# A change to a kernel

A Trainium2 kernel in raw Bass. Each change is traced through the code before it is run; then its result is given, and at the end why.

## The inputs

From the reference program:

~~~python
kernel_name = 'mk_conv_seq_d1_conv_nchw256_4bc06a'
_drawn_inputs = setup_inputs
def setup_inputs(seed: int = 0):
    np.random.seed(seed)
    _w = jnp.asarray
    def _rec_inputs():
        import jax
        import jax.numpy as jnp
        _gk = jax.random.key(seed)
        x = 7.22e-05 + 1 * jax.random.normal(jax.random.fold_in(_gk, 1), (32, 256, 32, 32), jnp.float32)
        return x
    x = _rec_inputs()
    def _L0_conv_setup():
        import jax, jax.numpy as jnp
        import numpy as np
        T_FRAME = 8
        BN_EPS = 1e-05
        def _conv1x1(x_flat, w, b):
            return jnp.einsum('oc,ncp->nop', w, x_flat) + b[None, :, None]
        key = jax.random.key(seed)
        ks = jax.random.split(key, 9)
        N, C, H, W = (32, 256, 32, 32)
        scale = 1.0 / np.sqrt(C)
        return {'x': jax.random.normal(ks[0], (N, C, H, W), dtype=jnp.float32), 'w1': jax.random.normal(ks[1], (C, C), dtype=jnp.float32) * scale, 'b1': jax.random.normal(ks[2], (C,), dtype=jnp.float32) * 0.01, 'w2': jax.random.normal(ks[3], (C, C), dtype=jnp.float32) * scale, 'b2': jax.random.normal(ks[4], (C,), dtype=jnp.float32) * 0.01, 'w0': jax.random.normal(ks[5], (C, C), dtype=jnp.float32) * scale, 'b0': jax.random.normal(ks[6], (C,), dtype=jnp.float32) * 0.01, 'gamma': jax.random.normal(ks[7], (C,), dtype=jnp.float32) * 0.1 + 1.0, 'beta': jax.random.normal(ks[8], (C,), dtype=jnp.float32) * 0.01}
    _L0_conv_all = _L0_conv_setup()
    _L0_conv_in = {k: v for k, v in _L0_conv_all.items() if k in ('w1', 'b1', 'w2', 'b2', 'w0', 'b0', 'gamma', 'beta', )}
    del _L0_conv_all
    return {
        "x": x,
        "L0_conv_w1": _L0_conv_in["w1"],
        "L0_conv_b1": _L0_conv_in["b1"],
        "L0_conv_w2": _L0_conv_in["w2"],
        "L0_conv_b2": _L0_conv_in["b2"],
        "L0_conv_w0": _L0_conv_in["w0"],
        "L0_conv_b0": _L0_conv_in["b0"],
        "L0_conv_gamma": _L0_conv_in["gamma"],
        "L0_conv_beta": _L0_conv_in["beta"],
    }
def setup_inputs(seed=0):
    import zlib
    import numpy as np
    out = dict(_drawn_inputs(seed))
    spreads = {}
    factors = {'L0_conv_b1': 8.0, 'L0_conv_b2': 8.0, 'L0_conv_b0': 8.0, 'L0_conv_beta': 8.0}
    for name, (base, spread) in spreads.items():
        noise = np.random.default_rng([zlib.crc32(name.encode()), seed]).standard_normal(out[name].shape)
        drawn = base * np.exp(spread * noise) if base else spread * noise
        out[name] = jnp.asarray(drawn.astype(out[name].dtype))
    for name, factor in factors.items():
        out[name] = (out[name] * factor).astype(out[name].dtype)
    return out
~~~

## The kernel

This version passes the check below. Parts that the changes do not touch are left out, as marked.

~~~python
from contextlib import ExitStack
import numpy as np
import concourse.bass as bass
from concourse import mybir
from concourse.alu_op_type import AluOpType as ALU
ACT = mybir.ActivationFunctionType
F32 = mybir.dt.float32
F32R = mybir.dt.float32r
AX_X = mybir.AxisListType.X
P = 128
T = 8
SBUF_START = 16640
EPS = 1e-5
# ... lines 14 to 49 stand in the diff
    step, eighth = divmod(k - LAG, STRIPS)
    return step, eighth // 4, eighth % 4 // 2, eighth % 2 == 1
def out_tiles(k):
    step, half, m, _ = out_quarter(k)
    if step == 0:
        return [(f, 4 * half + 2 * m + f) for f in range(2)]
    if step > 0:
        return [(step + 1, 4 * (step + 1) + 2 * half + m)]
    return [(T - 1, 4 * (T - 1) + 2 * half + m - N_OUT)]
def conv_attention_norm(nc, x, w1, b1, w2, b2, w0, b0, gamma, beta, out):
    N, C, H, W = x.shape
    HW = H * W
    VIDEOS = N // T
    assert C == 2 * P and HW == STRIPS * P and N % T == 0
    SCALE = float(C) ** -0.5
    CW = C + 2
    HALF = HW // 2
    x_d = x.rearrange("n (c p) h w -> n p c (h w)", p=P)
    out_d = out.rearrange("n (c p) h w -> n p c (h w)", p=P)
    attended_d = nc.dram_tensor("attended", (N, P, 2, HW), F32, kind="Internal").ap()
    with ExitStack() as ctx:
        def sem(name):
            return ctx.enter_context(nc.semaphore(name))
        places = {}
        top = [SBUF_START]
        def sb(name, shape, dt, at=None):
            size = int(np.prod(shape[1:])) * 4
            places[name] = top[0] if at is None else at
            if at is None:
                top[0] += -(-size // 32) * 32
            return nc.alloc_sbuf_tensor_at(name, shape, dt, offset=places[name])
        def psum(name, shape):
            return ctx.enter_context(nc.psum_tensor(name, shape, F32))
        stats = sb("stats", [P, 2, 2 * N, 6], F32)
        gamma_c = sb("gamma_c", [P, 2], F32)
        beta_c = sb("beta_c", [P, 2], F32)
        weights_loaded = sem("weights_loaded")
        ident_zero = sem("ident_zero")
        ident_ready = sem("ident_ready")
        prep_mm = sem("prep_mm")
        prep_hi = sem("prep_hi")
        prep_ready = sem("prep_ready")
        x_loaded = sem("x_loaded")
        x_hi = sem("x_hi")
        x_split = sem("x_split")
        scores_done = sem("scores_done")
        max_done = sem("max_done")
        shift_done = sem("shift_done")
# ... lines 98 to 111 stand in the diff
        out_copied = sem("out_copied")
        stats_done = sem("stats_done")
        out_stored = [sem(f"out_stored{i}") for i in range(STAGES)]
# ... lines 115 to 130 stand in the diff
        ident = sb("ident", [P, P], F32)
        r_all = sb("r_all", [P, T, STRIPS], F32)
        negmax = sb("negmax", [P, 2], F32)
        shift = sb("shift", [P, 2], F32)
        total = sb("total", [P, 2], F32)
        inverse = sb("inverse", [P, 2], F32)
        xh, xl = xs[:, :, 0], xs[:, :, 1]
# ... lines 138 to 148 stand in the diff
        pairs = [sb(f"pair{i}", [P, 2, 2, HW], F32, at=places[name] + k * FRAME) for i, (name, k) in enumerate(homes)]
        moments = sb("moments", [P, 2, 2], F32)
        varied = sb("varied", [P, 2], F32)
        root = sb("root", [P, 2], F32)
        guess = sb("guess", [P, 2], F32)
        error = sb("error", [P, 2], F32)
        gain = sb("gain", [P, 2], F32)
        offset = sb("offset", [P, 2], F32)
        chain = sem("chain")
        var_ready = sem("var_ready")
        root_ready = sem("root_ready")
        affine_ready = sem("affine_ready")
        pair_loaded = [sem(f"pair_loaded{i}") for i in range(RING)]
# ... lines 162 to 170 stand in the diff
            @block.gpsimd
            def _(pool):
                nc.gpsimd.memset(ident[:], 0.0).then_inc(ident_zero, 1)
# ... lines 174 to 200 stand in the diff
                            n = v * T + (frame if tile >= 0 else frame - T)
# ... lines 202 to 207 stand in the diff
                    for k in range(HEAD, SLOTS):
                        slot(v, k)
                    for k in range(HEAD):
# ... lines 211 to 222 stand in the diff
                        slot(end, k, last=True)
                    else:
                        slot(VIDEOS, k - SLOTS, tail=True)
# ... lines 226 to 233 stand in the diff
                with sp_.Fori(1, ROUNDS) as g:
                    for i in range(RING):
                        sp_.wait_ge(pair_stored[i], 16 * g)
                        load_pair(g * RING + i, i)
            @block.tensor
            def _(pe):
                def product(outs, weights, movings, start=True, stop=True):
                    n = len(weights)
                    for c, (w_hi, w_lo) in enumerate(weights):
                        for w, part in ((w_hi, 0), (w_hi, 1), (w_lo, 0)):
                            for h, o in enumerate(outs):
                                mm = nc.tensor.matmul(o, w, movings[c][h][part],
# ... lines 246 to 252 stand in the diff
                        nc.tensor.matmul(sp[0][:, i, 0:C], w1_s[:, o, span(i, i + 1)], w2_s[:, o, :],
                                         start=o == 0, stop=o == 1)
                for i in range(2):
                    for o in range(2):
                        nc.tensor.transpose(sp[1][:, i, span(o, o + 1)], w0_s[:, o, span(i, i + 1)], ident[:])
                for at, (w, b) in enumerate(((w2_s, b1_c), (w1_s, b2_c))):
                    for m in range(2):
                        for o in range(2):
                            nc.tensor.matmul(op[0][:, 2 * at + m:2 * at + m + 1], w[:, o, span(m, m + 1)],
                                             b[:, o:o + 1], start=o == 0, stop=o == 1)
                for o in range(2):
# ... lines 264 to 285 stand in the diff
                    halves = [slice(h * HALF, (h + 1) * HALF) for h in range(2)]
                    product([sp[BUFFER["scores", k]][:, h, :] for h in range(2)],
                            [(zh[:, c, a], zl[:, c, a]) for c in range(2)],
                            [[(xh[:, key, c, s], xl[:, key, c, s]) for s in halves] for c in range(2)]
                            ).then_inc(scores_done, 1)
                def make_z(v, frame):
# ... lines 292 to 301 stand in the diff
                                [(mh[:, c, span(m, m + 1)], ml[:, c, span(m, m + 1)]) for c in range(2)],
                                [[(xh[:, q, c, s], xl[:, q, c, s]) for s in halves] for c in range(2)]
                                ).then_inc(z_done, 1)
                def make_values(v, frame):
# ... lines 306 to 317 stand in the diff
                            mm = product([sp[BUFFER["values", index]][:, i, 0:CW]],
# ... lines 319 to 331 stand in the diff
                        if not second:
                            if m == 0:
                                pe.wait_ge(turned_split, nth(v, N_STRIP, STRIPS * step + 4 * half + 3))
                                pe.wait_ge(values_split, nth(v, N_VAL, 4 * (step + 1) + 3 if step >= 0 else -1))
# ... lines 336 to 363 stand in the diff
                    for k in range(HEAD, SLOTS):
                        slot(v, k)
                    for k in range(HEAD):
# ... lines 367 to 391 stand in the diff
                        act.wait_ge(z_done, nth(v, N_Z, index + m))
# ... lines 393 to 403 stand in the diff
                            if not (isinstance(v, int) and nth(v, N_OUT, tile - STAGES) <= 0):
# ... lines 405 to 439 stand in the diff
                    for k in range(HEAD, SLOTS):
                        slot(v, k)
                    for k in range(HEAD):
# ... lines 443 to 450 stand in the diff
                act.wait_ge(affine_ready, 1)
                def scale(n, i, g):
                    act.wait_ge(pair_loaded[i], 32 * (g + 1))
                    for c in range(2):
                        nc.scalar.activation(pairs[i][:, 0, c, :], pairs[i][:, 0, c, :], ACT.Identity,
                                             bias=offset[:, c:c + 1], scale=gain[:, c:c + 1]).then_inc(pair_scaled, 1)
# ... lines 457 to 463 left out
                with act.Fori(1, ROUNDS) as g:
                    for i in range(RING):
                        store(g * RING + i - 1, (i - 1) % RING)
                        scale(g * RING + i, i, g)
                store(N - 1, RING - 1)
                for i in range(RING):
                    act.wait_ge(pair_stored[i], 16 * ROUNDS)
            @block.vector
# ... lines 472 to 483 stand in the diff
                for j in range(2):
                    nc.vector.scalar_tensor_tensor(out=wvl[:, j, C:C + 1], in0=op[0][:, 2 + j:3 + j], scalar=SCALE,
                                                   in1=wvh[:, j, C:C + 1].bitcast(F32), op0=ALU.mult, op1=ALU.subtract)
                nc.vector.scalar_tensor_tensor(out=ml[:], in0=sp[0][:, :, 0:C], scalar=SCALE, in1=mh[:].bitcast(F32),
                                               op0=ALU.mult, op1=ALU.subtract)
                nc.vector.tensor_tensor(wvl[:, :, 0:C], sp[1][:, :, 0:C], wvh[:, :, 0:C].bitcast(F32),
                                        ALU.subtract).then_inc(prep_ready, 1)
# ... lines 491 to 517 stand in the diff
                        nc.vector.scalar_tensor_tensor(
# ... lines 519 to 529 stand in the diff
                        for frame, tile in out_tiles(k):
                            n = (v * T + (frame if tile >= 0 else frame - T)) * 2 + half
                            dve.wait_ge(out_copied, nth(v, N_OUT, tile))
                            nc.vector.bn_stats(stats[:, m, n, :], stage[:, tile % STAGES, :]).then_inc(stats_done, 1)
                def slot(v, k, first=False, last=False):
                    step, strip = divmod(k, STRIPS)
                    two = slice(k % 2, k % 2 + 1)
                    r = r_all[:, step, strip:strip + 1]
# ... lines 538 to 569 stand in the diff
                    for k in range(HEAD, SLOTS):
                        slot(v, k)
                    for k in range(HEAD):
# ... lines 573 to 579 stand in the diff
                def link(ins):
                    links[0] += 1
                    ins.then_inc(chain, 1)
                    dve.wait_ge(chain, links[0])
                dve.wait_ge(stats_done, VIDEOS * N_OUT)
                for c in range(2):
                    link(nc.vector.bn_aggr(moments[:, c, :], stats[:, c, :, :].rearrange("p n s -> p (n s)")))
                nc.vector.tensor_scalar(varied[:], moments[:, :, 1], EPS, None, ALU.add).then_inc(var_ready, 1)
                dve.wait_ge(root_ready, 1)
                link(nc.vector.reciprocal(guess[:], root[:]))
                for _ in range(2):
                    link(nc.vector.tensor_tensor(error[:], guess[:], guess[:], ALU.mult))
                    link(nc.vector.tensor_tensor(error[:], error[:], varied[:], ALU.mult))
                    link(nc.vector.tensor_scalar(error[:], error[:], -0.5, 1.5, ALU.mult, ALU.add))
                    link(nc.vector.tensor_tensor(guess[:], guess[:], error[:], ALU.mult))
                link(nc.vector.tensor_tensor(gain[:], guess[:], gamma_c[:], ALU.mult))
                link(nc.vector.tensor_tensor(error[:], gain[:], moments[:, :, 0], ALU.mult))
                nc.vector.tensor_tensor(offset[:], beta_c[:], error[:], ALU.subtract).then_inc(affine_ready, 1)
                with dve.Fori(0, ROUNDS) as g:
                    for i in range(RING):
                        for c in range(2):
                            dve.wait_ge(pair_scaled, 2 * (g * RING + i) + c + 1)
                            nc.vector.tensor_tensor(pairs[i][:, 0, c, :], pairs[i][:, 0, c, :], pairs[i][:, 1, c, :],
                                                    ALU.add).then_inc(pair_summed, 1)
# ... lines 604 to 620 left out
~~~

## The check

Each version is built for the chip and then run in the instruction-level simulator with its race detector on. The run must end, and the outputs must be finite and agree with the reference within bounds. A version can fail by a data race, a semaphore race, a deadlock, NaN or inf, wrong values, a read of memory that it has not written, or a refusal by the build. The simulator fills memory that was never written with NaN and refuses most reads of bytes that still belong to an earlier tile.

## Change 1, to the kernel above

~~~diff
--- before.py
+++ after.py
@@ -14,36 +14,44 @@
 STEPS = T - 1
 STRIPS = 8
 SLOTS = STEPS * STRIPS
-LAG = 5
-HEAD = 9
+BLOCK = 32
+CARRY = 4
+LAG = 8
+HEAD = 12
 XRING = 3
-STAGES = 4
+STAGES = 2
 N_STRIP = SLOTS
+N_PAIR = SLOTS // 4
 N_Z = 2 * STEPS
 N_VAL = 4 * T
 N_SPLIT = 2 * T
 N_OUT = 4 * T
+CARRIED = 16 * 16
 def nth(v, per_video, index):
     return v * per_video + (index + 1)
+def values_frame(k, last=False):
+    step, strip = divmod(k, STRIPS)
+    if k == SLOTS - 1:
+        return None if last else T
+    return step + 1 if strip == (STRIPS - 1 if step < 2 else 4) else None
+def nth_by_two(v, per_video, index):
+    assert per_video % 2 == 0 and index % 2 == 1
+    return (v * (per_video // 2) + (index + 1) // 2) * 2
 def units_of_slot(k):
     units = [("scores", k)]
     step, strip = divmod(k, STRIPS)
     if strip == STRIPS - 1:
         units += [("z", 2 * (step + 1) + m) for m in range(2)]
-    if strip == 4:
-        units += [("values", 4 * (step + 1) + j) for j in range(4)]
-    if k == SLOTS - 2:
-        units += [("values", N_VAL + j) for j in range(4)]
+    frame = values_frame(k)
+    if frame is not None:
+        units += [("values", 4 * frame + j) for j in range(4)]
     return units
+BUFFERS = 3
 UNITS = [u for k in range(SLOTS) for u in units_of_slot(k)]
-assert len(UNITS) % 2 == 0
-BUFFER = {u: n % 2 for n, u in enumerate(UNITS)}
-BUFFER |= {("values", j): BUFFER["values", N_VAL + j] for j in range(4)}
-BUFFER |= {("z", m): BUFFER["z", N_Z + m] for m in range(2)}
-def before_in_buffer(unit, last):
-    n = UNITS.index(unit) - 2
-    while last and UNITS[n][0] == "values" and UNITS[n][1] >= N_VAL:
-        n -= 2
+assert len(UNITS) % BUFFERS == 0
+BUFFER = {u: n % BUFFERS for n, u in enumerate(UNITS)}
+def before_in_buffer(unit):
+    n = UNITS.index(unit) - BUFFERS
     kind, index = UNITS[n]
     return (kind, index) if n >= 0 else (kind, index - {"scores": N_STRIP, "z": N_Z, "values": N_VAL}[kind])
 def out_quarter(k):
@@ -98,14 +106,14 @@
         exp_done = sem("exp_done")
         recip_done = sem("recip_done")
         probs_done = sem("probs_done")
-        turned = sem("turned")
+        flipped = sem("flipped")
+        carried = [sem(f"carried{i}") for i in range(2)]
         turned_hi = sem("turned_hi")
         turned_split = sem("turned_split")
         z_done = sem("z_done")
         z_hi = sem("z_hi")
         z_split = sem("z_split")
         values_done = sem("values_done")
-        values_added = sem("values_added")
         values_hi = sem("values_hi")
         values_split = sem("values_split")
         out_done = sem("out_done")
@@ -115,16 +123,17 @@
         xs = sb("xs", [P, XRING, 2, 2, HW], F32R)
         zs = sb("zs", [P, 2, 2, HW], F32R)
         vs = sb("vs", [P, 2, 2, STRIPS, C], F32R)
-        ps = sb("ps", [P, 2, 2, STRIPS, HALF], F32R)
-        probs = sb("probs", [P, 2, HW], F32)
-        raw = sb("raw", [P, 2, HW], F32)
-        vsum = sb("vsum", [P, 2, 2, CW], F32)
+        ps = sb("ps", [P, 2, 2, HALF // BLOCK, STRIPS, BLOCK], F32R)
+        Q = sb("Q", [P, 2, P // BLOCK, 2, STRIPS, BLOCK], F32)
+        turned = sb("turned", [P, 2 * P // BLOCK, STRIPS, BLOCK], F32)
+        probs = sb("probs", [P, HW], F32)
         stage = sb("stage", [P, STAGES, HALF], F32)
         mh = sb("mh", [P, 2, C], F32R)
         ml = sb("ml", [P, 2, C], F32R)
         wvh = sb("wvh", [P, 2, CW], F32R)
         wvl = sb("wvl", [P, 2, CW], F32R)
-        vbias = sb("vbias", [P, 2, CW], F32)
+        r_bias = sb("r_bias", [P, 1], F32)
+        b0_c = sb("b0_c", [P, 2], F32)
         u_c = sb("u_c", [P, 2], F32)
         b1_c = sb("b1_c", [P, 2], F32)
         b2_c = sb("b2_c", [P, 2], F32)
@@ -138,11 +147,10 @@
         zh, zl = zs[:, 0], zs[:, 1]
         vh, vl = vs[:, :, 0], vs[:, :, 1]
         ph, pl = ps[:, :, 0], ps[:, :, 1]
-        sp = [psum(f"sp{i}", [P, 2, HALF]) for i in range(2)]
-        tp = psum("tp", [P, STRIPS, P])
+        sp = [psum(f"sp{i}", [P, 2, HALF]) for i in range(BUFFERS)]
         op = [psum(f"op{i}", [P, HALF]) for i in range(2)]
         FRAME = 2 * HW * 4
-        homes = [("xs", 0), ("vs", 0), ("xs", 2), ("xs", 4), ("zs", 0), ("ps", 0), ("ps", 2), ("probs", 0)]
+        homes = [("xs", 0), ("xs", 2), ("vs", 0), ("xs", 4), ("zs", 0), ("Q", 0), ("ps", 0), ("ps", 2)]
         RING = len(homes)
         ROUNDS = N // RING
         assert N % RING == 0
@@ -162,9 +170,16 @@
         pair_scaled = sem("pair_scaled")
         pair_summed = sem("pair_summed")
         pair_stored = [sem(f"pair_stored{i}") for i in range(RING)]
-        w1_s = probs[:, 0, 0:2 * C].rearrange("p (t c) -> p t c", t=2)
-        w2_s = probs[:, 0, 2 * C:4 * C].rearrange("p (t c) -> p t c", t=2)
-        w0_s = probs[:, 1, 0:2 * C].rearrange("p (t c) -> p t c", t=2)
+        w1_s, w2_s, w0_s = [sb(name, [P, 2, C], F32, at=places["Q"] + n * 2 * C * 4)
+                            for n, name in enumerate(("w1_s", "w2_s", "w0_s"))]
+        def strip_of(parts, k):
+            blocks = parts.shape[1]
+            first = k % 2 + (8 * (k // 2 % 2) if blocks == HALF // BLOCK else 0)
+            return parts[:, first:first - k % 2 + 8:2].rearrange("p i j s -> p i (j s)")
+        def arrival(k):
+            return turned[:] if k // 2 % 2 == 0 else strips_landing[:, (k // 4) % 2]
+        landing = sb("landing", [P, XRING, 2, 2, HW], F32, at=places["xs"])[:, :, 1]
+        strips_landing = sb("strips_landing", list(ps.shape), F32, at=places["ps"])[:, :, 1]
         def span(a, b):
             return slice(a * P, b * P)
         with nc.Block() as block:
@@ -174,27 +189,52 @@
                 pool.wait_ge(ident_zero, 1)
                 nc.gpsimd.affine_select(out=ident[:], in_=ident[:], compare_op=ALU.not_equal, fill=1.0,
                                         base=0, pattern=[[-1, P]], channel_multiplier=1).then_inc(ident_ready, 1)
+                def turned_lo_of(v, k):
+                    half = (k // 4) % 2
+                    pool.wait_ge(turned_hi, nth(v, N_STRIP, k))
+                    nc.gpsimd.tensor_tensor(strip_of(pl[:, half], k), strip_of(arrival(k), k),
+                                            strip_of(ph[:, half].bitcast(F32), k), ALU.subtract
+                                            ).then_inc(turned_split, 1)
+                for k in range(CARRY, HEAD):
+                    turned_lo_of(0, k - CARRY)
+                with pool.Fori(0, VIDEOS - 1) as v:
+                    for k in range(HEAD, SLOTS):
+                        turned_lo_of(v, k - CARRY)
+                    for k in range(HEAD):
+                        turned_lo_of(v + 1, k - CARRY)
+                for k in range(HEAD, SLOTS + CARRY):
+                    turned_lo_of(VIDEOS - 1, k - CARRY)
             @block.sync
             def _(sp_):
                 for dst, src in ((w1_s, w1), (w2_s, w2), (w0_s, w0)):
-                    sp_.dma_start(dst, src.rearrange("(t p) c -> p t c", p=P)).then_inc(weights_loaded, 16)
+                    sp_.dma_start(dst[:], src.rearrange("(t p) c -> p t c", p=P)).then_inc(weights_loaded, 16)
                 with nc.allow_non_contiguous_dma(reason="five columns of 256 numbers"):
-                    for dst, src in ((b1_c, b1), (b2_c, b2), (gamma_c, gamma), (beta_c, beta)):
+                    for dst, src in ((b1_c, b1), (b2_c, b2), (b0_c, b0), (gamma_c, gamma), (beta_c, beta)):
                         sp_.dma_start(dst[:], src.rearrange("(t p) -> p t", p=P)).then_inc(weights_loaded, 16)
-                for j in range(2):
-                    sp_.dma_start(vbias[:, j, 0:C], b0.partition_broadcast(P)).then_inc(weights_loaded, 16)
-                sp_.dma_start(raw[:], x_d[0]).then_inc(x_loaded, 16)
-                sp_.wait_ge(x_split, 2)
-                sp_.dma_start(raw[:], x_d[1]).then_inc(x_loaded, 16)
+                def load_x(v, frame):
+                    sp_.dma_start(landing[:, frame % T % XRING], x_d[v * T + frame]).then_inc(x_loaded, 16)
+                def carry(v, k):
+                    sp_.wait_ge(flipped, nth(v, N_STRIP, k))
+                    if k // 2 % 2 == 0 and not (isinstance(v, int) and nth(v, N_STRIP, k - 4) <= 0):
+                        sp_.wait_ge(turned_split, nth_by_two(v, N_STRIP, k - 4))
+                    to = arrival(k)
+                    base = to.shape[1] - 2 * P // BLOCK if k // 2 % 2 else 0
+                    for i in range(P // BLOCK):
+                        for j in range(P // BLOCK):
+                            sp_.dma_start(
+                                to[BLOCK * j:BLOCK * (j + 1), base + 2 * i:base + 2 * i + 2],
+                                Q[BLOCK * i:BLOCK * (i + 1), k // 2 % 2, j]).then_inc(carried[k // 2 % 2], 16)
                 def load_pair(n, i):
                     sp_.dma_start(pairs[i][:, 0], attended_d[n]).then_inc(pair_loaded[i], 16)
                     sp_.dma_start(pairs[i][:, 1], x_d[n]).then_inc(pair_loaded[i], 16)
                 def slot(v, k, first=False, last=False, tail=False):
                     step, strip = divmod(k, STRIPS)
-                    load = step + 2 if strip == 2 else T + 1 if k == SLOTS - 2 else None
-                    if load is not None and not tail and not (last and load >= T):
-                        sp_.wait_ge(x_split, nth(v, N_SPLIT, 2 * load - 1))
-                        sp_.dma_start(raw[:], x_d[v * T + load]).then_inc(x_loaded, 16)
+                    if not tail:
+                        if strip == 0:
+                            sp_.wait_ge(z_done, nth(v, N_Z, 2 * step + 1))
+                            load_x(v, step + 1)
+                        if k % 4 == 1:
+                            carry(v, k)
                     _, half, m, second = out_quarter(k)
                     if second and not (first and k < LAG):
                         for frame, tile in out_tiles(k):
@@ -202,6 +242,11 @@
                             sp_.wait_ge(out_copied, nth(v, N_OUT, tile))
                             sp_.dma_start(attended_d[n][:, m, half * HALF:(half + 1) * HALF],
                                           stage[:, tile % STAGES, :]).then_inc(out_stored[tile % STAGES], 16)
+                    if k % 4 == 3 and not tail:
+                        carry(v, k)
+                    if k == SLOTS - 5 and not last and not tail:
+                        sp_.wait_ge(x_hi, nth(v, N_SPLIT, 2 * 7))
+                        load_x(v, T)
                 for k in range(HEAD):
                     slot(0, k, first=True)
                 with sp_.Fori(0, VIDEOS - 1) as v:
@@ -211,12 +256,12 @@
                         slot(v + 1, k)
                 end = VIDEOS - 1
                 left = {
-                    STRIPS * 6: [(0, z_done, nth(end, N_Z, 2 * 6 + 1))],
-                    STRIPS * 6 + LAG: [(1, out_done, nth(end, N_OUT, 4 * 6 + 3)),
-                                       (2, values_done, nth(end, N_VAL, 4 * 7 + 3))],
-                    SLOTS: [(3, scores_done, VIDEOS * N_STRIP), (4, scores_done, VIDEOS * N_STRIP)],
-                    SLOTS + 1: [(5, out_done, nth(end, N_OUT, 4 * 7 + 1)), (6, out_done, nth(end, N_OUT, 4 * 7 + 1)),
-                                (7, turned, VIDEOS * N_STRIP)],
+                    STRIPS * 6: [(0, [(z_done, nth(end, N_Z, 2 * 6 + 1))])],
+                    SLOTS - 3: [(1, [(values_done, nth(end, N_VAL, 4 * 7 + 3))])],
+                    SLOTS: [(2, [(out_done, nth(end, N_OUT, 4 * 6 + 3))]),
+                            (3, [(scores_done, VIDEOS * N_STRIP)]), (4, [])],
+                    SLOTS + 3: [(5, [(c, VIDEOS * N_PAIR * CARRIED) for c in carried])],
+                    SLOTS + 4: [(6, [(out_done, nth(end, N_OUT, 4 * 7 + 1))]), (7, [])],
                 }
                 for k in range(HEAD, SLOTS + LAG):
                     if k < SLOTS:
@@ -226,8 +271,9 @@
                     if k == STRIPS * 6:
                         for s in out_stored:
                             sp_.wait_ge(s, 16 * end * N_OUT // STAGES)
-                    for i, done, count in left.get(k, []):
-                        sp_.wait_ge(done, count)
+                    for i, waits in left.get(k, []):
+                        for done, count in waits:
+                            sp_.wait_ge(done, count)
                         load_pair(i, i)
                 for s in out_stored:
                     sp_.wait_ge(s, 16 * VIDEOS * N_OUT // STAGES)
@@ -246,7 +292,7 @@
                                                       start=start and c == 0 and part == 0 and w is w_hi,
                                                       stop=stop and c == n - 1 and w is w_lo)
                     return mm
-                pe.wait_ge(weights_loaded, 16 * 9)
+                pe.wait_ge(weights_loaded, 16 * 8)
                 pe.wait_ge(ident_ready, 1)
                 for i in range(2):
                     for o in range(2):
@@ -264,22 +310,19 @@
                     mm = nc.tensor.matmul(op[0][:, 4:5], b1_c[:, o:o + 1].to_broadcast([P, P]),
                                           b2_c[:, o:o + 1], start=o == 0, stop=o == 1)
                 mm.then_inc(prep_mm, 1)
-                def wait_buffer(v, unit, last=False):
-                    kind, index = before_in_buffer(unit, last)
+                def wait_buffer(v, unit):
+                    kind, index = before_in_buffer(unit)
                     if kind == "scores":
                         if not (isinstance(v, int) and nth(v, N_STRIP, index) <= 0):
                             pe.wait_ge(exp_done, nth(v, N_STRIP, index))
                     elif kind == "z":
                         pe.wait_ge(z_split, nth(v, N_Z, index))
                     else:
-                        pe.wait_ge(values_added, nth(v, N_VAL, index))
-                def scores(v, k, last):
+                        pe.wait_ge(values_split, nth(v, N_VAL, index))
+                def scores(v, k):
                     step, strip = divmod(k, STRIPS)
                     key = max(step - 1, 0) % XRING
-                    if isinstance(v, int) and v == 0 and k < 2:
-                        pe.wait_ge(values_added, 4)
-                    else:
-                        wait_buffer(v, ("scores", k), last)
+                    wait_buffer(v, ("scores", k))
                     if strip == 0:
                         pe.wait_ge(z_split, nth(v, N_Z, 2 * step + 1))
                     a = span(strip, strip + 1)
@@ -292,10 +335,7 @@
                     for m in range(2):
                         index = 2 * frame + m
                         q = frame % STEPS % XRING
-                        if index >= 2:
-                            wait_buffer(v, ("z", index))
-                        else:
-                            pe.wait_ge(prep_ready, 1)
+                        wait_buffer(v, ("z", index))
                         pe.wait_ge(x_split, nth(v, N_SPLIT, 2 * (frame if frame < STEPS else T) + 1))
                         halves = [slice(h * HALF, (h + 1) * HALF) for h in range(2)]
                         product([sp[BUFFER["z", index]][:, h, :] for h in range(2)],
@@ -306,12 +346,7 @@
                     q = frame % T % XRING
                     for j in range(4):
                         index = 4 * frame + j
-                        if index >= 4:
-                            wait_buffer(v, ("values", index))
-                        elif j >= 2:
-                            pe.wait_ge(values_added, j - 1)
-                        else:
-                            pe.wait_ge(z_split, 2)
+                        wait_buffer(v, ("values", index))
                         pe.wait_ge(x_split, nth(v, N_SPLIT, 2 * frame + 1))
                         for i in range(2):
                             a = span(2 * j + i, 2 * j + i + 1)
@@ -319,13 +354,6 @@
                                          [(xh[:, q, c, a], xl[:, q, c, a]) for c in range(2)],
                                          [[(wvh[:, c, :], wvl[:, c, :])] for c in range(2)])
                         mm.then_inc(values_done, 1)
-                def turn(v, k):
-                    pe.wait_ge(probs_done, nth(v, N_STRIP, k))
-                    if not (isinstance(v, int) and nth(v, N_STRIP, k - 1) <= 0):
-                        pe.wait_ge(turned_split, nth(v, N_STRIP, k - 1))
-                    for j in range(STRIPS):
-                        tr = nc.tensor.transpose(tp[:, j, :], probs[:, k % 2, span(j, j + 1)], ident[:])
-                    tr.then_inc(turned, 1)
                 def attend(v, k):
                     step, half, m, second = out_quarter(k)
                     for frame, tile in out_tiles(k):
@@ -336,28 +364,26 @@
                             if not (isinstance(v, int) and nth(v, N_OUT, tile - 2) <= 0):
                                 pe.wait_ge(out_copied, nth(v, N_OUT, tile - 2))
                         gs = range(4 * second, 4 * second + 4)
-                        mm = product([op[tile % 2][:, :]],
+                        mm = product([op[tile % 2][:].rearrange("p (n s) -> p n s", s=BLOCK)],
                                      [(vh[:, frame % 2, g, span(m, m + 1)], vl[:, frame % 2, g, span(m, m + 1)])
                                       for g in gs],
-                                     [[(ph[:, half, g, :], pl[:, half, g, :])] for g in gs],
+                                     [[(ph[:, half, :, g, :], pl[:, half, :, g, :])] for g in gs],
                                      start=not second, stop=second)
                         if second:
                             mm.then_inc(out_done, 1)
                 def slot(v, k, first=False, last=False):
                     step, strip = divmod(k, STRIPS)
-                    scores(v, k, last)
+                    scores(v, k)
                     if strip == STRIPS - 1 and not (last and step == STEPS - 1):
-                        make_z(v, step + 1 if step < STEPS - 1 else STEPS)
-                    if not (first and k == 0):
-                        turn(v, k - 1)
+                        make_z(v, step + 1)
                     if not (first and k < LAG):
                         attend(v, k)
-                    if strip == 4:
-                        make_values(v, step + 1)
-                    if k == SLOTS - 2 and not last:
-                        make_values(v, T)
-                make_z(0, 0)
-                make_values(0, 0)
+                    frame = values_frame(k, last)
+                    if frame is not None:
+                        make_values(v, frame)
+                pe.wait_ge(prep_ready, 1)
+                make_z(-1, STEPS)
+                make_values(-1, T)
                 for k in range(HEAD):
                     slot(0, k, first=True)
                 with pe.Fori(0, VIDEOS - 1) as v:
@@ -367,25 +393,23 @@
                         slot(v + 1, k)
                 for k in range(HEAD, SLOTS):
                     slot(VIDEOS - 1, k, last=True)
-                turn(VIDEOS, -1)
                 for k in range(LAG):
                     attend(VIDEOS, k)
             @block.scalar
             def _(act):
+                act.dma_start(landing[:, 0], x_d[0]).then_inc(x_loaded, 16)
                 act.wait_ge(prep_mm, 1)
                 nc.scalar.activation(mh[:], sp[0][:, :, 0:C], ACT.Copy, scale=SCALE).then_inc(prep_hi, 1)
                 nc.scalar.activation(wvh[:, :, 0:C], sp[1][:, :, 0:C], ACT.Copy).then_inc(prep_hi, 1)
                 def split_x(v, frame, c):
+                    q = frame % T % XRING
                     act.wait_ge(x_loaded, 16 * nth(v, T, frame))
-                    if frame == T:
-                        act.wait_ge(scores_done, nth(v, N_STRIP, SLOTS - 5))
-                    elif not (isinstance(v, int) and nth(v, N_STRIP, STRIPS * (frame - 1) - 1) <= 0):
-                        act.wait_ge(scores_done, nth(v, N_STRIP, STRIPS * (frame - 1) - 1))
-                    nc.scalar.activation(xh[:, frame % T % XRING, c, :], raw[:, c, :], ACT.Copy).then_inc(x_hi, 1)
+                    nc.scalar.activation(xh[:, q, c, :], landing[:, q, c, :], ACT.Copy).then_inc(x_hi, 1)
                 def values_hi_of(v, frame):
                     for j in range(4):
-                        act.wait_ge(values_added, nth(v, N_VAL, 4 * frame + j))
-                        nc.scalar.activation(vh[:, frame % 2, 2 * j:2 * j + 2, :], vsum[:, j % 2, :, 0:C],
+                        act.wait_ge(values_done, nth(v, N_VAL, 4 * frame + j))
+                        nc.scalar.activation(vh[:, frame % 2, 2 * j:2 * j + 2, :],
+                                             sp[BUFFER["values", 4 * frame + j]][:, :, 0:C],
                                              ACT.Copy).then_inc(values_hi, 1)
                 def z_hi_of(v, index):
                     for m in range(2):
@@ -393,11 +417,13 @@
                         nc.scalar.activation(zh[:, m, :], sp[BUFFER["z", index + m]][:].rearrange("p a b -> p (a b)"),
                                              ACT.Identity, bias=u_c[:, m:m + 1]).then_inc(z_hi, 1)
                 def turned_hi_of(v, k):
-                    half, strip = (k // 4) % 2, k % 4
-                    act.wait_ge(turned, nth(v, N_STRIP, k))
-                    nc.scalar.activation(ph[:, half, :, span(strip, strip + 1)], tp[:], ACT.Copy).then_inc(turned_hi, 1)
+                    act.wait_ge(carried[k // 2 % 2], CARRIED * nth(v, N_PAIR, k // 4))
+                    if k % 4 == 0 and not (isinstance(v, int) and v == 0 and k + CARRY - 1 < LAG):
+                        act.wait_ge(out_done, nth(v, N_OUT, out_tiles(k + CARRY - 1)[-1][1]))
+                    nc.scalar.activation(strip_of(ph[:, (k // 4) % 2], k), strip_of(arrival(k), k), ACT.Copy
+                                         ).then_inc(turned_hi, 1)
                 def copy_out(v, k):
-                    _, _, _, second = out_quarter(k)
+                    _, _, m, second = out_quarter(k)
                     if second:
                         for _, tile in out_tiles(k):
                             act.wait_ge(out_done, nth(v, N_OUT, tile))
@@ -405,35 +431,39 @@
                                 act.wait_ge(out_stored[tile % STAGES],
                                             16 * (v * (N_OUT // STAGES) + (tile - tile % STAGES) // STAGES))
                                 act.wait_ge(stats_done, nth(v, N_OUT, tile - STAGES))
-                            nc.scalar.activation(stage[:, tile % STAGES, :], op[tile % 2][:], ACT.Copy
-                                                 ).then_inc(out_copied, 1)
+                            for r in range(2):
+                                copy = nc.scalar.activation(
+                                    stage[:, tile % STAGES, span(2 * r, 2 * r + 2)].rearrange(
+                                        "p (k i s) -> p i k s", k=2, s=BLOCK),
+                                    op[tile % 2][:, span(2 * r, 2 * r + 2)].rearrange(
+                                        "p (i k s) -> p i k s", k=2, s=BLOCK),
+                                    ACT.Identity, bias=b0_c[:, m:m + 1])
+                            copy.then_inc(out_copied, 1)
                 def slot(v, k, first=False, last=False):
                     step, strip = divmod(k, STRIPS)
                     act.wait_ge(shift_done, nth(v, N_STRIP, k))
-                    if not (first and k < 2):
-                        act.wait_ge(turned, nth(v, N_STRIP, k - 2))
-                    nc.scalar.activation(probs[:, k % 2, :], sp[BUFFER["scores", k]][:].rearrange("p a b -> p (a b)"),
+                    if not (first and k < 1):
+                        act.wait_ge(flipped, nth(v, N_STRIP, k - 1))
+                    nc.scalar.activation(probs[:], sp[BUFFER["scores", k]][:].rearrange("p a b -> p (a b)"),
                                          ACT.Exp, bias=shift[:, k % 2:k % 2 + 1],
                                          accum_out=total[:, k % 2:k % 2 + 1]).then_inc(exp_done, 1)
                     if strip == STRIPS - 1 and not (last and step == STEPS - 1):
                         z_hi_of(v, 2 * (step + 1))
-                    if not (first and k == 0):
-                        turned_hi_of(v, k - 1)
+                    if not (first and k < CARRY):
+                        turned_hi_of(v, k - CARRY)
                     if not (first and k < LAG):
                         copy_out(v, k)
-                    if strip == 4:
-                        values_hi_of(v, step + 1)
-                    if k == SLOTS - 2 and not last:
-                        values_hi_of(v, T)
-                    if strip < 2:
-                        split_x(v, step + 1, strip)
-                    if k in (SLOTS - 4, SLOTS - 3) and not last:
-                        split_x(v, T, k - (SLOTS - 4))
+                    frame = values_frame(k, last)
+                    if frame is not None:
+                        values_hi_of(v, frame)
+                    if strip in (1, 2):
+                        split_x(v, step + 1, strip - 1)
+                    if k in (SLOTS - 3, SLOTS - 2) and not last:
+                        split_x(v, T, k - (SLOTS - 3))
                 for c in range(2):
-                    act.wait_ge(x_loaded, 16)
-                    nc.scalar.activation(xh[:, 0, c, :], raw[:, c, :], ACT.Copy).then_inc(x_hi, 1)
-                z_hi_of(0, 0)
-                values_hi_of(0, 0)
+                    split_x(0, 0, c)
+                z_hi_of(-1, 2 * STEPS)
+                values_hi_of(-1, T)
                 for k in range(HEAD):
                     slot(0, k, first=True)
                 with act.Fori(0, VIDEOS - 1) as v:
@@ -443,8 +473,9 @@
                         slot(v + 1, k)
                 for k in range(HEAD, SLOTS):
                     slot(VIDEOS - 1, k, last=True)
-                turned_hi_of(VIDEOS, -1)
                 for k in range(LAG):
+                    if k < CARRY:
+                        turned_hi_of(VIDEOS, k - CARRY)
                     copy_out(VIDEOS, k)
                 act.wait_ge(var_ready, 1)
                 nc.scalar.activation(root[:], varied[:], ACT.Sqrt).then_inc(root_ready, 1)
@@ -472,12 +503,10 @@
             def _(dve):
                 nc.vector.memset(wvh[:, :, CW - 1:CW].bitcast(F32), 0.0)
                 nc.vector.memset(wvl[:, :, CW - 1:CW].bitcast(F32), 0.0)
-                dve.wait_ge(weights_loaded, 16 * 9)
-                nc.vector.memset(vbias[:, :, CW - 1:CW], 0.0)
                 dve.wait_ge(prep_mm, 1)
                 nc.vector.tensor_scalar(u_c[:], op[0][:, 0:2], SCALE, None, ALU.mult)
+                nc.vector.tensor_scalar(r_bias[:], op[0][:, 4:5], SCALE, None, ALU.mult)
                 for j in range(2):
-                    nc.vector.tensor_scalar(vbias[:, j, C:C + 1], op[0][:, 4:5], SCALE, None, ALU.mult)
                     nc.vector.tensor_scalar(wvh[:, j, C:C + 1], op[0][:, 2 + j:3 + j], SCALE, None, ALU.mult
                                             ).then_inc(prep_hi, 1)
                 dve.wait_ge(prep_hi, 4)
@@ -491,27 +520,17 @@
                 def split_x(v, frame, c):
                     q = frame % T % XRING
                     dve.wait_ge(x_hi, nth(v, N_SPLIT, 2 * frame + c))
-                    nc.vector.tensor_tensor(xl[:, q, c, :], raw[:, c, :], xh[:, q, c, :].bitcast(F32),
+                    nc.vector.tensor_tensor(xl[:, q, c, :], landing[:, q, c, :], xh[:, q, c, :].bitcast(F32),
                                             ALU.subtract).then_inc(x_split, 1)
                 def values_of(v, frame):
-                    def add(j):
-                        index = 4 * frame + j
-                        dve.wait_ge(values_done, nth(v, N_VAL, index))
-                        if index >= 2:
-                            dve.wait_ge(values_split, nth(v, N_VAL, index - 2))
-                        nc.vector.tensor_tensor(vsum[:, j % 2, :, :], sp[BUFFER["values", index]][:, :, 0:CW],
-                                                vbias[:], ALU.add).then_inc(values_added, 1)
-                    def lo(j):
+                    for j in range(4):
+                        values = sp[BUFFER["values", 4 * frame + j]]
                         dve.wait_ge(values_hi, nth(v, N_VAL, 4 * frame + j))
-                        nc.vector.tensor_copy(r_all[:, frame % T, 2 * j:2 * j + 2], vsum[:, j % 2, :, C])
-                        nc.vector.tensor_tensor(vl[:, frame % 2, 2 * j:2 * j + 2, :], vsum[:, j % 2, :, 0:C],
+                        nc.vector.tensor_scalar(r_all[:, frame % T, 2 * j:2 * j + 2], values[:, :, C], r_bias[:], None,
+                                                ALU.add)
+                        nc.vector.tensor_tensor(vl[:, frame % 2, 2 * j:2 * j + 2, :], values[:, :, 0:C],
                                                 vh[:, frame % 2, 2 * j:2 * j + 2, :].bitcast(F32),
                                                 ALU.subtract).then_inc(values_split, 1)
-                    add(0)
-                    for j in range(4):
-                        if j < 3:
-                            add(j + 1)
-                        lo(j)
                 def z_lo_of(v, index):
                     for m in range(2):
                         dve.wait_ge(z_hi, nth(v, N_Z, index + m))
@@ -519,11 +538,6 @@
                             out=zl[:, m, :], in0=sp[BUFFER["z", index + m]][:].rearrange("p a b -> p (a b)"),
                             scalar=u_c[:, m:m + 1], in1=zh[:, m, :].bitcast(F32), op0=ALU.add,
                             op1=ALU.subtract).then_inc(z_split, 1)
-                def turned_lo_of(v, k):
-                    half, a = (k // 4) % 2, span(k % 4, k % 4 + 1)
-                    dve.wait_ge(turned_hi, nth(v, N_STRIP, k))
-                    nc.vector.tensor_tensor(pl[:, half, :, a], tp[:], ph[:, half, :, a].bitcast(F32),
-                                            ALU.subtract).then_inc(turned_split, 1)
                 def statistics(v, k):
                     _, half, m, second = out_quarter(k)
                     if second:
@@ -538,32 +552,35 @@
                     dve.wait_ge(scores_done, nth(v, N_STRIP, k))
                     nc.vector.tensor_reduce(negmax[:, two], sp[BUFFER["scores", k]][:].rearrange("p a b -> p (a b)"),
                                             AX_X, ALU.max, negate=True).then_inc(max_done, 1)
+                    if strip == 0:
+                        dve.wait_ge(values_split, nth(v, N_VAL, 4 * step + 3))
                     dve.wait_ge(max_done, nth(v, N_STRIP, k))
                     nc.vector.scalar_tensor_tensor(out=shift[:, two], in0=negmax[:, two], scalar=r, in1=r,
                                                    op0=ALU.subtract, op1=ALU.add).then_inc(shift_done, 1)
-                    if strip == STRIPS - 1 and not (last and step == STEPS - 1):
-                        z_lo_of(v, 2 * (step + 1))
                     dve.wait_ge(exp_done, nth(v, N_STRIP, k))
                     nc.vector.reciprocal(inverse[:, two], total[:, two]).then_inc(recip_done, 1)
                     dve.wait_ge(recip_done, nth(v, N_STRIP, k))
-                    nc.vector.tensor_scalar(probs[:, k % 2, :], probs[:, k % 2, :], inverse[:, two], None,
-                                            ALU.mult).then_inc(probs_done, 1)
-                    if not (first and k == 0):
-                        turned_lo_of(v, k - 1)
+                    nc.vector.tensor_scalar(probs[:], probs[:], inverse[:, two], None, ALU.mult).then_inc(probs_done, 1)
+                    dve.wait_ge(probs_done, nth(v, N_STRIP, k))
+                    if not (isinstance(v, int) and nth(v, N_PAIR, k // 4 - 1) <= 0):
+                        dve.wait_ge(carried[k // 2 % 2], CARRIED * nth(v, N_PAIR, k // 4 - 1))
+                    nc.vector.transpose(Q[:, k // 2 % 2, :, k % 2].rearrange("p jj j s -> p j jj s"), probs[:]
+                                        ).then_inc(flipped, 1)
+                    if strip == STRIPS - 1 and not (last and step == STEPS - 1):
+                        z_lo_of(v, 2 * (step + 1))
                     if not (first and k < LAG):
                         statistics(v, k)
-                    if strip == 4:
-                        values_of(v, step + 1)
-                    if k == SLOTS - 2 and not last:
-                        values_of(v, T)
-                    if strip < 2:
-                        split_x(v, step + 1, strip)
-                    if k in (SLOTS - 4, SLOTS - 3) and not last:
-                        split_x(v, T, k - (SLOTS - 4))
+                    frame = values_frame(k, last)
+                    if frame is not None:
+                        values_of(v, frame)
+                    if strip in (1, 2):
+                        split_x(v, step + 1, strip - 1)
+                    if k in (SLOTS - 3, SLOTS - 2) and not last:
+                        split_x(v, T, k - (SLOTS - 3))
                 for c in range(2):
                     split_x(0, 0, c)
-                z_lo_of(0, 0)
-                values_of(0, 0)
+                z_lo_of(-1, 2 * STEPS)
+                values_of(-1, T)
                 for k in range(HEAD):
                     slot(0, k, first=True)
                 with dve.Fori(0, VIDEOS - 1) as v:
@@ -573,7 +590,6 @@
                         slot(v + 1, k)
                 for k in range(HEAD, SLOTS):
                     slot(VIDEOS - 1, k, last=True)
-                turned_lo_of(VIDEOS, -1)
                 for k in range(LAG):
                     statistics(VIDEOS, k)
                 links = [0]
~~~

### Trace

**1. The diff, hunk by hunk.**
- Constants: `LAG` 8, `HEAD` 12, `CARRY` 4, `STAGES` 2, `N_PAIR` 14, `CARRIED` 256. `sp` gets three buffers, and `before_in_buffer` steps back by three units.
- Semaphores: `turned` and `values_added` go; `flipped` and `carried[2]` come.
- Memory: `raw`, `vsum`, `vbias` and `tp` go. `Q`, `turned`, `r_bias` and `b0_c` come. `ps` is reshaped, and `landing` and `strips_landing` alias the low halves of `xs` and `ps`.
- gpsimd: takes `turned_lo_of`.
- sync: `load_x`, `carry`, and new tail loads of the pairs.
- tensor: no `turn`; the start-up calls use video -1.
- scalar: `turned_hi_of` waits on `carried` and sometimes on `out_done`; `copy_out` permutes and adds `b0_c`.
- vector: one `probs`, a block transpose into `Q`, and values read straight from PSUM.

**2. Unit table and PSUM.** There are 56 scores, 14 z and 32 values units, 102 in all, and 102 / 3 = 34, so the assert holds. Three `sp` of two banks plus two `op` banks make eight banks.
Start-up: z14, z15 and values 32..35 stand at positions 96..101, in buffers 0, 1, 2, 0, 1, 2. For z14 the predecessor is scores 53, and `nth(-1, 56, 53)` is -2, so it is skipped. Values 33 waits `z_split` 1, values 34 waits 2, and values 35 waits `values_split` 1. Scores 0 steps to position -3, values 33, and waits `values_split` 2. `pe.wait_ge(prep_ready, 1)` guards the preparation data in `sp[0]` and `sp[1]`. These counts are consistent.

**3. Weights count and new constants.** Three matrices and five vectors give eight DMAs, which matches `16 * 8`. The vector queue no longer waits on `weights_loaded`, but it waits on `prep_mm`, which the tensor queue raises after that count. `b0_c` is read after `out_done`, which also descends from it. `r_bias` is written before an instruction that raises `prep_hi`, and `dve.wait_ge(prep_hi, 4)` follows.

**4. Does `load_x` overwrite a frame still being read?** At step s the load goes to ring place (s+1)%3, which held frame s-2. Its last readers are the scores of step s-1, and `z_done` for 2s+1 is raised after them in tensor order, where the Trainium skill says matmuls complete in program order. Frame T goes to place 0, which held frame 6; its last reader, z 13, was awaited at slot 48. `x_hi` at count 15 shows that frame 7 has arrived, so two loads do not share `x_loaded` in flight. The low part is made in place from `landing`, after the high part.

**5. Is the transposed layout right?** The transpose turns 32x32 blocks, so `Q[32i + key, pair, jj, par, j, query]` holds query block i. `carry` sends it to partition 32jj + key, block base + 2i + par. `strip_of` picks par, par+2, ... below 8, or from 8 for an odd pair in the 16-block form. In `copy_out` the op columns (i k s) go to the stage columns (k i s), which restores strip 2r+k, block i. The layout is consistent.

**6. Does the odd pair's carry overwrite `pl` too early?** At slot 11 it writes half 0, blocks 8 to 15. The sync queue first does the store, with `sp_.wait_ge(out_copied, nth(v, N_OUT, tile))` for tiles 2 and 3, the last attends of half 0. That wait closes it. The even pair at k=5 waits `turned_split` at `nth_by_two(0, 56, 1)` = 2, so slots 0 and 1 have left `turned`. Reuse of `Q` in slots 4 and 5 waits `carried[0]` at 256.

**7. The scalar wait on `out_done`.** The lines are `if k % 4 == 0 and not (isinstance(v, int) and v == 0 and k + CARRY - 1 < LAG)` and `act.wait_ge(out_done, nth(v, N_OUT, out_tiles(k + CARRY - 1)[-1][1]))`.
- Video 0, k=0 and k=4: 3 and 7 are below 8, so there is no wait.
- k=8, called in slot 12: `out_tiles(11)` ends in tile 3; count 4 comes from the attend of slot 11. Good.
- Next video, slot 4, k=0: `out_quarter(3)` gives step -1, half 0, m 1, tile 28+1-32 = -3. The count is 32v-2, met by the attend of slot 3. Good.
- Next video, slot 0, k=-4: what tile does `out_tiles(-1)` name?

`divmod(-1 - 8, 8)` is (-2, 7). Step is -2, half 1, m 1. `out_tiles` has no branch for step -2; every negative step falls to `4 * (T - 1) + 2 * half + m - N_OUT` = 28+2+1-32 = -1. The slot meant, 55 of the previous video, has step 5 and tile 27, which is -5 in these terms. The wait therefore asks for `nth(v, 32, -1)` = 32v, every output tile of the previous video, where 32v-4 was due.

**8. Who raises `out_done` to 32v?** Tile -1 is finished by the attend in slot 7 of the same new video: `out_quarter(7)` is step -1, eighth 7, half 1, m 1, second. That attend needs the turned strips 52..55, through `pe.wait_ge(turned_split, nth(v, N_STRIP, STRIPS * step + 4 * half + 3))` with step -1 and half 1, which is index -1. Those strips' high parts are `turned_hi_of(v, -4..-1)`, and the scalar queue stands in front of the first of them. gpsimd waits for `turned_hi` before each low part, so `turned_split` cannot come either.

A second cycle: the scalar queue has done exp 0 only. Scores 4 reuses the buffer of scores 1 and waits for exp 1, so the tensor queue cannot pass slot 4.

**9. Is that wait really emitted?** In the first trip of `act.Fori(0, VIDEOS - 1)`, the body runs slots 12..55 with v, then `for k in range(HEAD)` with v+1. The other queues show `slot(v + 1, k)` there, and the context of this hunk ends with the same line. Neither `first` nor a literal v of 0 applies, so slot 0 calls `turned_hi_of(v + 1, -4)`, and -4 % 4 is 0 in Python. The condition cannot skip it: v+1 comes from the loop variable and stands for video 1. The target in the first trip is 32, while at most 28 tiles are finished by the attend of slot 55. Nothing else increments `out_done`.

**10. Remaining places.** `vh` reuse: values frame 2 at slot 15 follows attend 15 in tensor order, frame T follows attend 55, and frame 1 follows attend 7. `carried` counts: the next carry of a parity starts only after the former total was awaited, by way of `turned_split` or `flipped`. The largest new buffers fit, with a total near 175 KiB. The transpose with a two-dimensional input and a four-dimensional output is not ruled out by the printed lines; the Trainium skill does not say.

**11. Weighing.** Video 0 traces cleanly up to its slot 55. On entering video 1, the scalar queue waits for a tile whose inputs it must itself make, on every schedule. No earlier race or bad value was found. The forecast is a hang at the first crossing from one video to the next; a build refusal of the transpose operands is the main rival.

Verdict before the run: it deadlocks (chance of passing: 4 in 100).

### Result

The version deadlocked.

~~~text
DeadlockException: Deadlock detected!
simulate(): machine quiescent with 33 timeline(s) still parked — deadlock:
  core 0 I-10983: parked on SemWait { wait: SyncWait { sync_type: semaphore, id: 115, ant_name: Some("flipped"), wait_mode: sem_ge_reg, wait_value: None, wait_reg: Some("SP_tmp_1328") }, receive_overhead_ns: 0 }
  core 0 I-309: parked on SemWait { wait: SyncWait { sync_type: semaphore, id: 118, ant_name: Some("turned_hi"), wait_mode: sem_ge_reg, wait_value: None, wait_reg: Some("Pool_tmp_306") }, receive_overhead_ns: 35 }
  core 0 I-4642: parked on SemWait { wait: SyncWait { sync_type: semaphore, id: 112, ant_name: Some("exp_done"), wait_mode: sem_ge_reg, wait_value: None, wait_reg: Some("PE_tmp_4639") }, receive_overhead_ns: 29 }
  core 0 I-7683: parked on SemWait { wait: SyncWait { sync_type
~~~

## Trying a fix

Steps 7 to 9 found it: `out_tiles(-1)` names tile -1 where -5 is due. The message's `turned_hi`, `flipped` and `exp_done` waits are Pool, SP and PE behind the halted scalar queue; its cut hides that queue. Mending `out_tiles` also serves the tail call with `VIDEOS`.

~~~diff
--- before.py
+++ after.py
@@ -64,5 +64,5 @@
     if step > 0:
         return [(step + 1, 4 * (step + 1) + 2 * half + m)]
-    return [(T - 1, 4 * (T - 1) + 2 * half + m - N_OUT)]
+    return [(T + step, 4 * (T + step) + 2 * half + m - N_OUT)]
 def conv_attention_norm(nc, x, w1, b1, w2, b2, w0, b0, gamma, beta, out):
     N, C, H, W = x.shape
~~~

Step -1 still gives frame 7, so the other callers keep their tiles. Step -2 gives frame 6 and tile -5, a count of 32v-4, which the attend of slot 55 reaches; the tail asks for 124. The readers of half 1 remain guarded. The risk is a second fault at the first crossing, in the tail's reuse of memory, or in the final comparison, none of which the first run reached. The counts traced there agree, so passing is likely. Chance of passing: 83 in 100.

The patched version passed the check.

The pass confirms that the one-line repair cures the hang, on the simulator only; the patched version was not run on a chip. It adds no wait and gives up nothing of the change. Other printed calls of `out_tiles` start at slot 0, so no other place needs mending. In the try, "none of which the first run reached" is too wide: by the trace, that run entered the first crossing and stopped there.

## Why change 1 failed

The rule: a wait must not name a result that the waiting queue must still feed. It follows from the in-order queues in the code. A chip would hang too (not run); the Trainium skill's page on debugging hangs lists unsatisfiable semaphore waits as a cause.

Before the change, `out_tiles` was asked only for slots from 0 up. With `LAG` 5 the step never fell below -1, where the old last line is right.

The trace in hindsight. The forecast was right, and by the real cause. Steps 7 to 9 decided it.

Step 10 is false at "a total near 175 KiB": the printed buffers, `ps` at 64 KiB, `xs` 48, `vs` 32, `zs` and `Q` 16 each, `turned` 8 and the rest, come to about 204 KiB, ending near 221 KiB once `SBUF_START` is added, still below 224.

Step 4's "which held frame s-2" holds only from step 2 on. At steps 0 and 1 of a later video the load replaces frames 7 and 5 of the video before, whose last readers also stand before the awaited `z_done` in tensor order, so its conclusion stands. Step 9 misplaces one line: the scalar queue's `slot(v + 1, k)` opens the hunk that follows the `Fori`, and no hunk ends with it.

The patched version's pass settles the open doubt about the transpose's operands for the check: it was built, ran to the end and gave values within bounds.

To carry over. When a helper that turns an index into the result to wait for gains a caller outside its old range, evaluate it by hand at the ends of the new range, and check that the awaited result does not need work queued behind the wait.
